# A change to a kernel

A Trainium2 kernel in raw Bass. Each change is traced through the code before it is run; then its result is given, and at the end why.

## The inputs

From the reference program:

~~~python
kernel_name = 'mk_flamingo_gated_d1_seqx_r2_6e1307'
~~~

The reference program's inputs, by name, type and shape:

~~~text
x: float32 [4, 1024, 2048]
ctx_4096: float32 [4, 64, 2048]
g_xattn: float32 [1]
g_ffn: float32 [1]
L0_xattn_Wq: float32 [2048, 2048]
L0_xattn_bq: float32 [2048]
L0_xattn_Wk: float32 [2048, 2048]
L0_xattn_bk: float32 [2048]
L0_ffn_Wq: float32 [64, 2048]
L0_ffn_Wr: float32 [48, 64]
L0_ffn_aux_keys: float32 [512, 64]
L0_ffn_aux_values: float32 [512, 2048]
L0_ffn_Wvd: float32 [128, 2048]
L0_ffn_Wvu: float32 [2048, 128]
L0_ffn_Wu1: float32 [512, 2048]
L0_ffn_bu1: float32 [512]
L0_ffn_Wu2: float32 [1, 512]
L0_ffn_bu2: float32 [1]
L0_ffn_gate_w1: float32 []
L0_ffn_gate_bias: float32 []
L0_ffn_log_rel: float32 [512]
~~~

## The kernel

This version passes the check below. Parts that the changes do not touch are left out, as marked.

~~~python
from contextlib import ExitStack
import concourse.bass as bass
from concourse import mybir
P = 128
D = 2048
KC = D // P
BATCH, SEQ, NCTX = 4, 1024, 64
TILES = BATCH * SEQ // P
PAIRS = TILES // 2
CR = BATCH * NCTX
HU = 512
BOT, RDIM, NSLOT, VB, TOPK = 64, 48, 512, 128, 8
QN = 512
QUADS, LANES = 4, 32
WQ_RING = 3
GROUPS = KC // 4
# ... lines 17 to 34 left out
def f32(ap):
    return ap.bitcast(F32)
def past(engine, sem, n):
    if not (isinstance(n, int) and n <= 0):
        engine.wait_ge(sem, n)
# ... lines 40 to 44 left out
def at(t, i):
    return t[:, bass.ds(i, 1), :].rearrange("p o n -> p (o n)")
class Memory:
    def __init__(self, nc, ctx, tag):
        self.nc, self.ctx, self.tag = nc, ctx, tag
    def sb(self, name, shape, dt=F32):
        return self.ctx.enter_context(self.nc.sbuf_tensor(f"{self.tag}_{name}", shape, dt))
    def ps(self, name, shape=(P, QN), dt=F32):
        return self.ctx.enter_context(self.nc.psum_tensor(f"{self.tag}_{name}", list(shape), dt))
    def sem(self, name):
        return self.ctx.enter_context(self.nc.semaphore(f"{self.tag}_{name}"))
def transpose_group(pe, bank, src, g, ident, rows=P, spread=False):
    for k in range(4):
        c = 4 * g + k
# ... lines 59 to 64 stand in the diff
        rows, T, ctxT, KT = keep["rows"], keep["T"], keep["ctxT"], keep["KT"]
        ident, ones, bias = keep["ident"], keep["ones"], keep["bias_cols"]
        crow = [keep["cent"][:, r * KC // 2:(r + 1) * KC // 2, :].rearrange("p c n -> p (c n)").bitcast(F32)
                for r in range(2)]
        raw = m.sb("bias_rows", [2 * KC, P])
        stats = [m.sb(f"stats{r}", [P, 4, 6]) for r in range(2)]
        mv = [m.sb(f"mv{r}", [P, 2]) for r in range(2)]
        diag = [m.sb(f"diag{r}", [P, P]) for r in range(2)]
        kf = [m.sb(f"key_f32_{u}", [P, CR]) for u in range(2)]
# ... lines 74 to 82 stand in the diff
        rows_in = [m.sem(f"rows_in{u}") for u in range(2)]
        wq_summed, wq_mean = m.sem("wq_summed"), m.sem("wq_mean")
        turned, hi_done, lo_done = m.sem("turned"), m.sem("hi_done"), m.sem("lo_done")
# ... lines 86 to 108 stand in the diff
                    sp.wait_ge(turned, C + GROUPS * (2 * j + u - 1))
                    load(sp, 2 * j + u, u)
            load_wq(sp, io, keep, 0)
            for u in range(2):
                sp.wait_ge(turned, C + GROUPS * (KC + u - 1))
                load_wq(sp, io, keep, u + 1)
        @block.gpsimd
        def _(pool):
            pool.memset(ident[:], 0.0).then_inc(ident_zero, 1)
            pool.memset(ones[:], 1.0).then_inc(ident_done, 1)
            pool.wait_ge(ident_zero, 1)
            pool.affine_select(out=ident[:], in_=ident[:], compare_op=ALU.not_equal, fill=1.0, base=0,
# ... lines 121 to 143 stand in the diff
                    if not first:
                        pe.wait_ge(biased, n - 1)
                    for g in range(GROUPS):
                        pe.wait_ge(lo_done, C + GROUPS * n + g + 1)
                        for c in range(4 * g, 4 * g + 4):
                            ins = split_product(pe, kp[u][:, 0:CR], (T[u][0][:, c, :], T[u][1][:, c, :]),
# ... lines 150 to 167 stand in the diff
        def ctx_part(n, part):
            r, g = n // GROUPS, n % GROUPS
# ... lines 170 to 176 stand in the diff
                                   bank[g][:].rearrange("p (k n) -> p k n", k=4),
                                   ACT.Copy).then_inc(hi_done, 1)
            def key_parts(n, u):
# ... lines 180 to 189 stand in the diff
                        act.wait_ge(wq_mean, 1)
                        wq_high(act, keep, 0).then_inc(next_hi, 1)
            for n in range(C):
# ... lines 193 to 207 stand in the diff
                    dve.tensor_tensor(T[u][1][:, 4 * g:4 * g + 4, :],
                                      bank[g][:].rearrange("p (k n) -> p k n", k=4),
                                      f32(T[u][0][:, 4 * g:4 * g + 4, :]), ALU.subtract).then_inc(lo_done, 1)
            def key_parts(n, u):
                dve.wait_ge(product, n + 1)
                dve.tensor_scalar(kf[u][:], kp[u][:, 0:CR], bias[:, bass.ds(n, 1)], None,
                                  ALU.add).then_inc(biased, 1)
                dve.drain()
                dve.scalar_tensor_tensor(dot[:], kf[u][:], bias[:, bass.ds(KC + n, 1)], dot[:],
                                         ALU.mult, ALU.add).then_inc(dot_done, 1)
                dve.wait_ge(key_hi, n + 1)
                hi = f32(KT[0][:, bass.ds(n, 1), :]).rearrange("p o n -> p (o n)")
                dve.tensor_tensor(KT[1][:, bass.ds(n, 1), :].rearrange("p o n -> p (o n)"), kf[u][:], hi,
                                  ALU.subtract)
            def body(j, last=False):
# ... lines 223 to 228 stand in the diff
                        wq_negative_mean(dve, keep, 0).then_inc(wq_mean, 1)
# ... lines 230 to 242 stand in the diff
                dve.drain()
# ... lines 244 to 257 stand in the diff
                              ATT_SCALE, None, ALU.mult)
def wq_slot(n):
    return (2, 0, 1)[n % WQ_RING]
def load_wq(sp, io, keep, n):
    sp.dma_start(keep["rows"][wq_slot(n)][:], io["Wq"][n * P:(n + 1) * P, :]).then_inc(keep["wq_in"][n % WQ_RING], 16)
def wq_sum(act, keep, n):
    rows = keep["rows"][wq_slot(n)]
    act.wait_ge(keep["wq_in"][n % WQ_RING], 16 * (n // WQ_RING + 1))
    return act.activation(rows[:], rows[:], ACT.Copy, accum_out=keep["wq_sum"][:, n:n + 1])
def wq_negative_mean(dve, keep, n):
    return dve.tensor_scalar(keep["wq_nmean"][:, n:n + 1], keep["wq_sum"][:, n:n + 1], -1.0 / D, None, ALU.mult)
def wq_high(act, keep, n):
    return act.activation(keep["T"][n % 2][0][:].rearrange("p c x -> p (c x)"), keep["rows"][wq_slot(n)][:],
                          ACT.Identity, bias=keep["wq_nmean"][:, n:n + 1])
def wq_low(dve, keep, n):
    hi, lo = (t[:].rearrange("p c x -> p (c x)") for t in keep["T"][n % 2])
    return dve.scalar_tensor_tensor(lo, keep["rows"][wq_slot(n)][:], keep["wq_nmean"][:, n:n + 1], f32(hi),
                                    ALU.add, ALU.subtract)
def score_weights_block(nc, io, scr, keep):
    with ExitStack() as ctx:
        m = Memory(nc, ctx, "sw")
# ... lines 279 to 285 stand in the diff
        out_hi, out_lo = m.sem("out_hi"), m.sem("out_lo")
        block = ctx.enter_context(nc.Block())
        HALVES = [slice(h * KC // 2, (h + 1) * KC // 2) for h in range(2)]
        @block.sync
        def _(sp):
            load_ffn(sp, io, rows, keep["ffn_in"], 0)
            for n in range(WQ_RING, KC):
                if n > WQ_RING:
                    sp.wait_ge(lo_done, n - WQ_RING)
                load_wq(sp, io, keep, n)
            for n in range(1, FFN_RING):
                sp.wait_ge(lo_done, KC - FFN_RING + n)
                load_ffn(sp, io, rows, keep["ffn_in"], n)
            for k in range(KC // 4):
                sp.wait_ge(out_lo, 2 * k + 2)
                for part in range(2):
                    sp.dma_start(scr["mt"][part].rearrange("(c p) n -> p c n", p=P)[:, 4 * k:4 * k + 4, :],
                                 f32(out[part][:, 4 * k:4 * k + 4, :])).then_inc(keep["mt_out"], 16)
# ... lines 304 to 312 stand in the diff
                    pool.dma_start(scr["cent"][part].rearrange("(p c) n -> p c n", c=KC)[:, HALVES[h], :],
                                   f32(ctxT[part][:, HALVES[h], :])).then_inc(keep["cent_out"], 16)
        @block.scalar
        def _(act):
            def row_sum(n):
                wq_sum(act, keep, n).then_inc(row_summed, 1)
            def weights_hi(n):
                act.wait_ge(row_mean, n)
                if n > 1:
                    act.wait_ge(used, n - 1)
                wq_high(act, keep, n).then_inc(hi_done, 1)
            row_sum(1)
            for n in range(1, KC):
# ... lines 326 to 328 left out
                if n == 6:
                    act.wait_ge(summed, 1)
                if n in (6, 7):
                    act.activation(ctxT[0][:, HALVES[n - 6], :], cent[:, HALVES[n - 6], :],
                                   ACT.Copy).then_inc(cent_hi, 1)
            for b in range(KC // 2):
                act.wait_ge(product, b + 1)
                act.activation(out[0][:, 2 * b:2 * b + 2, :], bank[b][:].rearrange("p (c n) -> p c n", c=2),
                               ACT.Copy).then_inc(out_hi, 1)
        @block.vector
        def _(dve):
# ... lines 340 to 342 left out
            def weights_lo(n):
                dve.wait_ge(hi_done, n)
                wq_low(dve, keep, n).then_inc(lo_done, 1)
            row_mean_of(1)
            for n in range(1, KC):
# ... lines 348 to 350 left out
                if n in (6, 7):
                    dve.wait_ge(cent_hi, n - 5)
                    dve.tensor_tensor(ctxT[1][:, HALVES[n - 6], :], cent[:, HALVES[n - 6], :],
                                      f32(ctxT[0][:, HALVES[n - 6], :]), ALU.subtract).then_inc(cent_lo, 1)
            for b in range(KC // 2):
                dve.wait_ge(out_hi, b + 1)
                dve.tensor_tensor(out[1][:, 2 * b:2 * b + 2, :], bank[b][:].rearrange("p (c n) -> p c n", c=2),
                                  f32(out[0][:, 2 * b:2 * b + 2, :]), ALU.subtract).then_inc(out_lo, 1)
        @block.tensor
        def _(pe):
            def step(n, u, first=False, last=False):
                hi, lo = T[u]
                if not first:
                    pe.wait_ge(lo_done, n)
                for c in range(KC):
# ... lines 366 to 368 left out
                    if last and c % 2 == 1:
                        ins.then_inc(product, 1)
# ... lines 371 to 388 left out
def load_ffn(sp, io, rows, sems, n):
    (src, r), u = ffn_jobs(io)[n], ffn_buffer(n)
# ... lines 391 to 393 left out
    else:
        sp.dma_start(rows[u][0:r, :], src).then_inc(sems[u], 16)
def ffn_block(nc, io, scr, keep):
    with ExitStack() as ctx:
        m = Memory(nc, ctx, "fw")
        ident, W = keep["ident"], keep["weights"]
        rows = keep["rows"]
# ... lines 401 to 411 left out
        bank = [m.ps(f"bank{i}") for i in range(GROUPS)]
        ps_av, ps_small, ps_rk, ps_g = m.ps("av"), m.ps("small"), m.ps("rk"), m.ps("g")
        rows_in = keep["ffn_in"]
        small_in, late_in, wvu_stored = m.sem("small_in"), m.sem("late_in"), m.sem("wvu_stored")
        turned, hi_done, lo_done = m.sem("turned"), m.sem("hi_done"), m.sem("lo_done")
        product, av_out, av_turned, av_kept = m.sem("product"), m.sem("av_out"), m.sem("av_turned"), m.sem("av_kept")
        keys_turned, keys_out, wr_turned, wr_out = (m.sem("keys_turned"), m.sem("keys_out"),
                                                    m.sem("wr_turned"), m.sem("wr_out"))
        wr2_done, ak2_done = m.sem("wr2_done"), m.sem("ak2_done")
        rk_ready, rk_out, g_ready = m.sem("rk_ready"), m.sem("rk_out"), m.sem("g_ready")
        slot_f32, slot_hi = m.sem("slot_f32"), m.sem("slot_hi")
        rs1, rs2, q2s = keep["rs1"], keep["rs2"], keep["q2s"]
        row_sum, row_nmean = m.sb("row_sum", [P, 1]), m.sb("row_nmean", [P, 1])
        centred = m.sem("centred")
        block = ctx.enter_context(nc.Block())
# ... lines 427 to 432 left out
        jobs = [(r, dst) for (_, r), dst in zip(ffn_jobs(io), targets)]
        @block.sync
        def _(sp):
            sp.dma_start(wr[:], io["Wr"]).then_inc(small_in, 16)
            sp.dma_start(ak[:], io["aux_keys"].rearrange("(t p) b -> p t b", p=P)).then_inc(small_in, 16)
            for half in range(2):
                sp.dma_start(logr[BOT:BOT + 2, half * NSLOT:(half + 1) * NSLOT],
                             io["log_rel"].rearrange("(a n) -> a n", a=1).broadcast_to([2, NSLOT])
                             ).then_inc(small_in, 16)
            for n in range(FFN_RING, len(jobs)):
                sp.wait_ge(turned, GROUPS * (n - FFN_RING + 1))
                load_ffn(sp, io, rows, rows_in, n)
            for n in ("bu1", "wu2"):
                sp.dma_start(keep[n][:], io[n].rearrange("(a n) -> a n", a=1).broadcast_to([P, HU])
# ... lines 447 to 456 stand in the diff
            def turn_values(k):
                pe.wait_ge(av_out, k + 1)
                if k:
                    pe.wait_ge(av_kept, k)
                for t in range(2):
                    ins = pe.transpose(ps_rk[:, t * P:(t + 1) * P], avT[:, t * P:(t + 1) * P], ident[:])
                ins.then_inc(av_turned, 1)
            for n, (r, _) in enumerate(jobs):
                if n in CENTRED_JOBS:
                    pe.wait_ge(centred, CENTRED_JOBS.index(n) + 1)
                else:
                    pe.wait_ge(rows_in[ffn_buffer(n)], 16 * (n // FFN_RING + 1))
                for g in range(GROUPS):
                    if n:
                        pe.wait_ge(lo_done, GROUPS * (n - 1) + g + 1)
                    transpose_group(pe, bank[g], rows[ffn_buffer(n)], g, ident, r,
                                    n in CENTRED_JOBS).then_inc(turned, 1)
                if n in PRODUCTS:
                    pe.wait_ge(lo_done, GROUPS * n)
# ... lines 476 to 478 left out
                    ins.then_inc(product, 1)
                if n - 1 in PRODUCTS:
                    turn_values(PRODUCTS.index(n - 1))
                if n == 2:
                    pe.wait_ge(small_in, 16 * 4)
                    for t in range(4):
                        ins = pe.transpose(ps_small[0:BOT, t * P:(t + 1) * P], ak[:, t, :], ident[:])
                    ins.then_inc(keys_turned, 1)
                    pe.transpose(ps_g[0:BOT, 0:RDIM], wr[:], ident[0:RDIM, 0:RDIM]).then_inc(wr_turned, 1)
# ... lines 488 to 502 left out
        def _(act):
            def centre(n):
                own, r = rows[ffn_buffer(n)], jobs[n][0]
                act.wait_ge(rows_in[ffn_buffer(n)], 16 * (n // FFN_RING + 1))
                act.activation(own[0:r, :], own[0:r, :], ACT.Copy, accum_out=row_sum[0:r, :])
                act.drain()
                act.activation(row_nmean[0:r, :], row_sum[0:r, :], ACT.Copy, scale=-1.0 / D)
                act.drain()
                act.activation(own[0:r, :], own[0:r, :], ACT.Identity,
                               bias=row_nmean[0:r, 0:1]).then_inc(centred, 1)
            for n, (r, dst) in enumerate(jobs):
# ... lines 514 to 519 left out
                if n == 6:
                    act.wait_ge(product, 1)
                if n == 8:
                    act.wait_ge(product, 2)
                for g in range(GROUPS):
                    act.wait_ge(turned, GROUPS * n + g + 1)
                    act.activation(dst[0][:, 4 * g:4 * g + 4, :],
                                   bank[g][:, 0:4 * r].rearrange("p (k n) -> p k n", k=4),
                                   ACT.Copy).then_inc(hi_done, 1)
                if n == 2:
                    act.wait_ge(small_in, 16 * 4)
                    act.activation(wr2[:, 0:BOT], wr[:], ACT.Copy)
                    act.activation(wr2[:, BOT:2 * BOT], wr[:], ACT.Copy).then_inc(wr2_done, 1)
                    act.activation(ak2[:, :, 0:BOT], ak[:], ACT.Copy, scale=0.125)
                    act.activation(ak2[:, :, BOT:2 * BOT], ak[:], ACT.Copy, scale=0.125).then_inc(ak2_done, 1)
                if n == 7:
# ... lines 536 to 538 left out
                    act.activation(rs2[BOT:BOT + 2, :], logr[BOT:BOT + 2, :], ACT.Copy).then_inc(slot_hi, 1)
        @block.vector
        def _(dve):
            dve.memset(q2s[BOT:BOT + 2, :].bitcast(F32), 1.0)
            for n, (r, dst) in enumerate(jobs):
                if n == CENTRED_JOBS[0]:
                    dve.wait_ge(keep["mt_out"], MT_STORED)
                for g in range(GROUPS):
                    turned_group = bank[g][:, 0:4 * r].rearrange("p (k n) -> p k n", k=4)
                    if n == WVU:
                        dve.wait_ge(turned, GROUPS * n + g + 1)
                        dve.tensor_copy(wvuT[:, 4 * g:4 * g + 4, :], turned_group).then_inc(lo_done, 1)
                    else:
                        dve.wait_ge(hi_done, high_parts(n) + g + 1)
                        dve.tensor_tensor(dst[1][:, 4 * g:4 * g + 4, :], turned_group,
                                          f32(dst[0][:, 4 * g:4 * g + 4, :]), ALU.subtract).then_inc(lo_done, 1)
                if n in PRODUCTS:
                    dve.wait_ge(product, PRODUCTS.index(n) + 1)
# ... lines 557 to 575 left out
                if n == 7:
                    dve.wait_ge(slot_hi, 1)
                    dve.tensor_tensor(rs2[0:BOT, 0:NSLOT], gate2[0:BOT, :], f32(rs1[0:BOT, 0:NSLOT]), ALU.subtract)
                    dve.tensor_tensor(rs2[0:BOT, NSLOT:2 * NSLOT], akT8[0:BOT, :],
                                      f32(rs1[0:BOT, NSLOT:2 * NSLOT]), ALU.subtract)
                    dve.tensor_tensor(rs2[BOT:BOT + 1, :], logr[BOT:BOT + 1, :], f32(rs2[BOT:BOT + 1, :]),
                                      ALU.subtract)
            dve.wait_ge(late_in, 32)
            dve.tensor_scalar(keep["wu2"][:], keep["wu2"][:], 0.5, None, ALU.mult)
# ... lines 585 to 595 stand in the diff
def join_batch_b(sp, scr, done, part, k):
    sp.dma_start(scr["b"][part, :, :, :, k, :],
                 scr[("mt", "cent")[k]][part].rearrange("(p c) (b n) -> p c b n", c=KC, n=NCTX)).then_inc(done, 16)
def load_joined_b(sp, scr, keep, b):
    for part in range(2):
        sp.dma_start(f32(keep["bw"][part][:, :, 0:2 * NCTX]),
                     scr["b"][part, :, :, bass.ds(b, 1), :, :].rearrange("p c o k n -> p c (o k n)")
                     ).then_inc(keep["b_in"], 16)
def load_ctx(sp, scr, keep, b):
    for half in range(2):
        sp.dma_start(f32(keep["ctx_out"][1][half * NCTX:(half + 1) * NCTX, b % 2, :]),
                     scr["ctx"][b * NCTX:(b + 1) * NCTX, :]).then_inc(keep["ctx_in"][b % 2], 16)
def context_high(act, keep, done, b):
    hi, raw = keep["ctx_out"]
    act.wait_ge(keep["ctx_in"][b % 2], 32 * (b // 2 + 1))
    act.activation(hi[:, b % 2, :], f32(raw[:, b % 2, :]), ACT.Copy).then_inc(done, 1)
def context_low(engine, keep, high_done, done, b):
    hi, raw = keep["ctx_out"]
    engine.wait_ge(high_done, b + 1)
    engine.tensor_tensor(raw[:, b % 2, :], f32(raw[:, b % 2, :]), f32(hi[:, b % 2, :]),
                         ALU.subtract).then_inc(done, 1)
def load_batch_b(sp, scr, keep, b):
    for part in range(2):
        for k, name in enumerate(("mt", "cent")):
            sp.dma_start(f32(keep["bw"][part][:, :, k * NCTX:(k + 1) * NCTX]),
                         scr[name][part].rearrange("(p c) n -> p c n", c=KC)[:, :, bass.ds(b * NCTX, NCTX)]
                         ).then_inc(keep["b_in"], 16)
def token_block(nc, io, scr, keep):
    with ExitStack() as ctx:
        m = Memory(nc, ctx, "tk")
        ident = keep["ident"]
        bw, wu, rs1, rs2, av = keep["bw"], keep["wu"], keep["rs1"], keep["rs2"], keep["av"]
        blocks, plain = keep["blocks"], keep["plain"]
# ... lines 629 to 651 left out
        bank = [m.ps(f"bank{i}") for i in range(2)]
        psA, psB = m.ps("hidden_sum"), [m.ps(f"b_sum{u}") for u in range(2)]
        psR, psS, psM = m.ps("router"), m.ps("slots"), m.ps("small")
        cT, tgx = keep["ctxT"], keep["tgx"]
# ... lines 656 to 660 left out
        S = {n: m.sem(n) for n in (
            "cw_product", "cw_padded", "cw_scaled", "cw_high", "cw_low", "cw_stored", "cw_in", "joined", "turned", "x_hi",
            "x_lo", "b_sum", "c_sum",
            "row_sum", "mean", "squares", "rstd1", "neg_scores", "exp", "att", "att_turned", "att_hi", "att_lo",
# ... lines 665 to 669 left out
        mean, var, rstd, learned = (keep["stats"][:, :, k] for k in range(4))
        v = {n: hw[:, k * TILES:(k + 1) * TILES] for k, n in enumerate(names)}
        total, rowsum, half_bu2 = (hw[:, len(names) * TILES + k:len(names) * TILES + k + 1] for k in range(3))
        ps_total = psA
        b_in = keep["b_in"]
        block = ctx.enter_context(nc.Block())
        G = GROUPS
        def load_batch_cw(sp, b):
            for half in range(2):
                sp.dma_start(f32(cw1[half * NCTX:(half + 1) * NCTX, :]),
                             scr["cw"][0, bass.ds(b * NCTX, NCTX), :]).then_inc(S["cw_in"], 16)
# ... lines 681 to 687 stand in the diff
        def _(sp):
            sp.wait_ge(keep["mt_out"], MT_STORED)
            sp.wait_ge(keep["cent_out"], 16 * 4)
            load_batch_b(sp, scr, keep, 0)
            for r in range(2):
                sp.wait_ge(S["cw_low"], r + 1)
                for part, src in ((0, f32(cw_hi[r])), (1, cw_lo[r])):
                    sp.dma_start(scr["cw"][part, r * P:(r + 1) * P, :], src).then_inc(S["cw_stored"], 16)
# ... lines 696 to 698 left out
            for t in range(1, 8):
                load_tile(sp, t)
                if 1 < t < 6:
                    join_batch_b(sp, scr, S["joined"], *divmod(t - 2, 2))
            sp.wait_ge(S["cw_stored"], 64)
            sp.wait_ge(S["joined"], 64)
            with sp.Fori(1, BATCH) as b:
# ... lines 706 to 713 left out
            sp.wait_ge(S["turned"], G * TILES)
# ... lines 715 to 725 left out
        def _(pe):
# ... lines 727 to 738 left out
            def late_query(t):
                pe.wait_ge(S["query"], t + 1)
                past(pe, S["z_out"], t - 1)
                pe.transpose(q_turned_ps, q2, ident[:]).then_inc(S["q_turned"], 1)
# ... lines 743 to 756 left out
            def late_z(t, last=False):
                pe.wait_ge(S["w_out"], t + 1)
                pe.wait_ge(S["q_hi"], t + 1 if last else t + 2)
                pe.wait_ge(S["q_lo"], t + 1 if last else t + 2)
# ... lines 761 to 763 left out
            def tile(t, u, late=True, late_z_too=True, first=False, second=False, j=None):
# ... lines 765 to 785 left out
                pe.transpose(att_turned_ps, att2[u], ident[:]).then_inc(S["att_turned"], 1)
# ... lines 787 to 826 left out
        def _(act):
            def x_hi(t, u, g):
                act.wait_ge(S["turned"], G * t + g + 1)
                act.activation(xT[u][0][:, 4 * g:4 * g + 4, :], bank[g % 2][:].rearrange("p (k n) -> p k n", k=4),
                               ACT.Copy).then_inc(S["x_hi"], 1)
# ... lines 832 to 838 left out
            def late_q_hi(t):
# ... lines 840 to 842 left out
                act.activation(q2s[0:BOT, :], q_turned_ps[0:BOT, :], ACT.Copy).then_inc(S["q_hi"], 1)
            def att_hi(t):
                act.wait_ge(S["att_turned"], t + 1)
                act.activation(attS[:], att_turned_ps, ACT.Copy).then_inc(S["att_hi"], 1)
# ... lines 847 to 849 left out
            def late_w_out(t):
                act.wait_ge(S["w_turned"], t + 1)
                past(act, S["z_sum"], t)
                act.activation(wT, psR[:], ACT.Copy).then_inc(S["w_out"], 1)
# ... lines 854 to 856 left out
            def row_sum(t, u):
                act.wait_ge(keep["plain_in"], 16 * t + 16)
                act.activation(plain[:], plain[:], ACT.Copy, accum_out=rsum[u][:]).then_inc(S["row_sum"], 1)
            def squares(t, u):
                act.wait_ge(S["mean"], t + 1)
# ... lines 862 to 885 left out
            def context_hi(r):
                act.wait_ge(S["cw_scaled"], r + 1)
                act.activation(cw_hi[r], cw[r], ACT.Copy).then_inc(S["cw_high"], 1)
# ... lines 889 to 917 left out
            act.activation(keep["wvu_out"][0], f32(keep["wvu_out"][1]), ACT.Copy).then_inc(keep["wvu_hi"], 1)
# ... lines 919 to 921 left out
        def _(pool):
            def power(out, in_, tmp):
                pool.tensor_tensor(tmp, in_, keep["eps"][:], ALU.add)
                pool.drain()
                return pool.tensor_tensor(out, tmp, keep["minus_half"][:], ALU.pow)
            def first_mean(t, u):
                pool.wait_ge(S["row_sum"], t + 1)
                pool.tensor_tensor(mv[u][:, 0:1], rsum[u][:], keep["inv_d"][:], ALU.mult).then_inc(S["mean"], 1)
            def first_rstd(t, u):
                pool.wait_ge(S["squares"], t + 1)
                pool.tensor_tensor(mv[u][:, 1:2], rsq[u][:], keep["inv_d"][:], ALU.mult)
                pool.drain()
                power(rstd1[u][:], mv[u][:, 1:2], ve1[:]).then_inc(S["rstd1"], 1)
            def late(t, u):
                pool.drain()
# ... lines 937 to 953 left out
            pool.drain()
            pool.memset(keep["inv_d"][:], 1.0 / D)
            pool.drain()
            pool.memset(f32(cw2[NCTX:P, :]), 0.0).then_inc(S["cw_padded"], 1)
            pool.drain()
            pool.memset(keep["eps"][:], EPS).then_inc(S["kept_stats"], 1)
            pool.drain()
# ... lines 961 to 984 left out
        def _(dve):
            def turn_x(t, g):
                dve.transpose(bank[g % 2][:].rearrange("p (c k j) -> p c k j", c=4, j=LANES),
                              blocks[:].rearrange("p (k i c) -> p c k i", k=P // LANES, c=KC)[:, 4 * g:4 * g + 4]
                              ).then_inc(S["turned"], 1)
            def turn_ready(t):
                dve.wait_ge(keep["blocks_in"], 16 * QUADS * (t + 1))
            def x_lo(t, u, g):
                dve.wait_ge(S["x_hi"], G * t + g + 1)
                dve.tensor_tensor(xT[u][1][:, 4 * g:4 * g + 4, :], bank[g % 2][:].rearrange("p (k n) -> p k n", k=4),
                                  f32(xT[u][0][:, 4 * g:4 * g + 4, :]), ALU.subtract).then_inc(S["x_lo"], 1)
            def soft_scores(t, u, batch):
# ... lines 997 to 999 left out
                dve.drain()
# ... lines 1001 to 1003 left out
                dve.drain()
                dve.tensor_reduce(neg_max[:], neg_s, AX.X, ALU.min).then_inc(S["neg_scores"], 1)
            def soft_att(t, u, first):
                dve.wait_ge(S["exp"], t + 1)
                dve.reciprocal(einv[:], esum[:])
                dve.drain()
# ... lines 1010 to 1018 left out
            def late_stats(t, u, batch, first):
# ... lines 1020 to 1022 left out
                dve.tensor_tensor_reduce(junk, psB[u][:, NCTX:2 * NCTX], att2[u][:, 0:NCTX],
                                         keep["cov_scale"][:, 0:1], mvk[u][:, 1:2],
                                         ALU.mult, ALU.add, st2[u][:, 1:2]).then_inc(S["var1"], 1)
                dve.scalar_tensor_tensor(junk2, att2[u][:, 0:NCTX], 1.0, at(keep["mu_scaled"], batch),
                                         ALU.mult, ALU.mult, accum_out=shift[:])
                dve.drain()
                dve.tensor_tensor(st2[u][:, 0:1], shift[:], mvk[u][:, 0:1], ALU.add)
            def late_scale(t, u):
# ... lines 1031 to 1036 left out
                dve.scalar_tensor_tensor(hid[:, UA:HU], psA[:, 0:UB], st2[u][:, 2:3], keep["bu1"][:, UA:HU], ALU.mult,
                                         ALU.add).then_inc(S["hidden"], 1)
            def late_q_lo(t):
                dve.wait_ge(S["q_hi"], t + 1)
                dve.tensor_tensor(qS[BOT:P, :], q_turned_ps[BOT:P, :], f32(qS[BOT:P, :]),
                                  ALU.subtract).then_inc(S["q_lo"], 1)
            def late_poly(t):
                dve.wait_ge(S["square"], t + 1)
                dve.tensor_scalar(act1, act1, 0.044715, 1.0, ALU.mult, ALU.add).then_inc(S["poly"], 1)
            def late_slots(t):
# ... lines 1047 to 1049 left out
                dve.drain()
                dve.match_replace(picked, top8[:], psR[:], PICKED)
                dve.drain()
                dve.tensor_scalar(picked, picked, PICKED, OUT_OF_RANGE, ALU.is_lt, ALU.mult)
                dve.drain()
                dve.tensor_tensor_reduce(ws, psS[:], picked, 1.0, -3.0e38, ALU.add, ALU.max, wmax[:])
                dve.drain()
# ... lines 1057 to 1062 left out
            def late_z(t):
                dve.wait_ge(S["slot_exp"], t + 1)
                dve.reciprocal(winv[:], wsum[:])
                dve.drain()
# ... lines 1067 to 1069 left out
            def gates():
                def op(f, *args, **kw):
                    ins = f(*args, **kw)
                    dve.drain()
# ... lines 1074 to 1079 left out
                dve.tensor_scalar(v["one_plus"], v["ratio"], 1.0, None, ALU.add).then_inc(S["ready"], 1)
                context_low(dve, keep, keep["ctx_hi"], keep["ctx_lo"], 0)
                dve.drain()
# ... lines 1083 to 1090 left out
                dve.tensor_reduce(rowsum, v["log"], AX.X, ALU.add).then_inc(S["log_summed"], 1)
# ... lines 1092 to 1101 left out
                dve.tensor_scalar(v["u"], v["u"], keep["w1"][:, 0:1], keep["gb"][:, 0:1], ALU.mult,
                                  ALU.add).then_inc(S["squashed"], 1)
                dve.wait_ge(keep["wvu_hi"], 1)
                dve.tensor_tensor(keep["wvu_out"][1], f32(keep["wvu_out"][1]), f32(keep["wvu_out"][0]),
                                  ALU.subtract).then_inc(keep["wvu_lo"], 1)
# ... lines 1107 to 1116 left out
            def tile(t, u, j, late=True, late_z_too=True, last=False, first=False, second=False):
# ... lines 1118 to 1140 left out
                if first:
                    x_lo(t + 1, 1 - u, 0)
                    x_lo(t + 1, 1 - u, 1)
                    dve.drain()
# ... lines 1145 to 1165 left out
            def context_lo(r):
                dve.wait_ge(S["cw_high"], r + 1)
                dve.tensor_tensor(cw_lo[r], cw[r], f32(cw_hi[r]), ALU.subtract).then_inc(S["cw_low"], 1)
# ... lines 1169 to 1175 left out
            for g in range(G):
                x_lo(0, 0, g)
                if g < 2:
                    dve.drain()
# ... lines 1180 to 1201 left out
def output_block(nc, io, scr, keep):
    with ExitStack() as ctx:
        m = Memory(nc, ctx, "ob")
        ident = keep["ident"]
# ... lines 1206 to 1214 left out
        stored = [m.sem(f"stored{s}") for s in range(RING)]
        S = {n: m.sem(n) for n in ("scaled", "turned", "hi", "lo", "affine", "summed", "added")}
# ... lines 1217 to 1220 left out
        def _(sp):
            for s in (RING - 2, RING - 1):
                load_x(sp, io, x, x_in, s, s)
            for t in range(RING, TILES):
                b, k = divmod(t, PER_BATCH)
                if k == PER_BATCH - 1 and b + 1 < BATCH:
                    sp.wait_ge(S["summed"], 4 * PER_BATCH * b)
# ... lines 1228 to 1231 left out
        def _(pe):
            def turn(t, u):
                pe.wait_ge(S["scaled"], t + 1)
                pe.transpose(turn_ps[u][:, 0:P], az[u][:, 0:P], ident[:])
                pe.transpose(turn_ps[u][:, P:2 * P], az[u][:, P:2 * P], ident[:]).then_inc(S["turned"], 1)
            def chunk(t, u, n, b):
# ... lines 1238 to 1242 left out
                split_product(pe, po[n][:], (azT[u][:, P:2 * P], zl[u]), (wvu[0][:, cols], wvu[1][:, cols]),
                              False, True).then_inc(S["summed"], 1)
# ... lines 1245 to 1255 left out
        def _(act):
            def hi(t, u):
                act.wait_ge(S["turned"], t + 1)
                act.activation(azT[u], turn_ps[u][:, 0:2 * P], ACT.Copy).then_inc(S["hi"], 1)
# ... lines 1260 to 1279 left out
        def _(dve):
# ... lines 1281 to 1286 left out
            def lo(t, u):
# ... lines 1288 to 1290 left out
                dve.tensor_tensor(zl[u], turn_ps[u][:, P:2 * P], f32(azT[u][:, P:2 * P]),
                                  ALU.subtract).then_inc(S["lo"], 1)
            def add(t, s, n):
                dve.wait_ge(S["summed"], 4 * t + n + 1)
# ... lines 1295 to 1297 left out
                dve.tensor_tensor(x[s][:, cols], x[s][:, cols], po[n][:], ALU.add).then_inc(S["added"], 1)
            scale(0, 0)
            lo(0, 0)
            for t in range(TILES):
# ... lines 1302 to 1309 left out
                add(t, s, 3)
                b, k = divmod(t, PER_BATCH)
                if k == 5 and b + 1 < BATCH:
                    context_low(dve, keep, keep["ctx_hi"], keep["ctx_lo"], b + 1)
def gated_cross_attention_and_memory(nc, io):
    scr = {
        "mt": nc.dram_tensor("scratch_mt", [2, D, CR], F32).ap(),
        "cent": nc.dram_tensor("scratch_centred", [2, D, CR], F32).ap(),
        "b": nc.dram_tensor("scratch_b", [2, P, KC, BATCH, 2, NCTX], F32).ap(),
        "cw": nc.dram_tensor("scratch_cw", [2, CR, CWN], F32).ap(),
        "ctx": nc.dram_tensor("scratch_ctx", [CR, D], F32).ap(),
        "wvu": nc.dram_tensor("scratch_wvu", [P, D], F32).ap(),
    }
    with ExitStack() as outer:
        m = Memory(nc, outer, "k")
        keep = {
            "ident": m.sb("ident", [P, P]), "ones": m.sb("ones", [P, P]),
# ... lines 1327 to 1330 left out
            "rows": [m.sb(f"rows{u}", [P, D]) for u in range(FFN_RING)],
            "Z": [m.sb(f"turned{i}", [P, KC * CR], F32R) for i in range(2)],
        }
        way_out = m.sb("way_out", [P, 2 * CWN], F32R)
        keep["out_rows"] = keep["rows"][2:] + keep["rows"][:2]
        keep["blocks"], keep["plain"] = keep["rows"][2:]
        keep["cw_hi"] = [way_out[:, r * CWN:(r + 1) * CWN] for r in range(2)]
        keep["ctxT"] = [z[:].rearrange("p (c n) -> p c n", n=CR) for z in keep["Z"]]
        for n in ("tgx", "tgf", "w1", "gb", "bu2", "minus_half", "inv_d", "eps", "cov_scale"):
            keep[n] = m.sb(n, [P, 1])
        for n in ("f_x", "f_0", "f_att", "f_z"):
            keep[n] = m.sb(n, [P, TILES])
        for n in ("ctx_hi", "ctx_lo", "ctx_stored", "cent_out", "b_in", "wvu_in", "wvu_hi", "wvu_lo",
                  "mt_out", "blocks_in", "plain_in"):
            keep[n] = m.sem(n)
        for n, count in (("wq_in", WQ_RING), ("ffn_in", FFN_RING), ("ctx_in", 2),
                         ("out_x_in", OUT_RING)):
            keep[n] = [m.sem(f"{n}{i}") for i in range(count)]
# ... lines 1349 to 1354 stand in the diff
            keep["mt_low"] = m.sb("mt_low", [P, KC, CR], F32R)
            keep["KT"].append(m.sb("KT1", [P, KC, CR], F32R))
            keep["T"][0].append(m.sb("T01", [P, KC, P], F32R))
            keep["T"][1] += [m.sb(f"T1{i}", [P, KC, P], F32R) for i in range(2)]
            keep["wq_sum"], keep["wq_nmean"] = m.sb("wq_sum", [P, KC]), m.sb("wq_nmean", [P, KC])
            keys_block(nc, io, scr, keep)
            score_weights_block(nc, io, scr, keep)
        with ExitStack() as second:
            own = keep["out_rows"] if "out_rows" in keep else keep["rows"]
# ... lines 1364 to 1371 left out
            W = keep["weights"] = [m.sb(f"weights{i}", [P, KC * (BW + UB)], F32R) for i in range(2)]
# ... lines 1373 to 1386 left out
_INS = {"x": "x", "ctx_4096": "ctx", "g_xattn": "g_xattn", "g_ffn": "g_ffn", "L0_xattn_Wq": "Wq",
        "L0_xattn_bq": "bq", "L0_xattn_Wk": "Wk", "L0_xattn_bk": "bk", "L0_ffn_Wq": "fWq", "L0_ffn_Wr": "Wr",
# ... lines 1389 to 1392 left out
_SHAPES = {"x": (BATCH * SEQ, D), "ctx": (CR, D), "g_xattn": (1, 1), "g_ffn": (1, 1), "bu2": (1, 1),
# ... lines 1394 to 1400 left out
    arrays, io = {}, {}
# ... lines 1402 to 1406 left out
        io[short] = nc.dram_tensor(f"in_{short}_dram", a.shape, _mybir.dt.from_np(a.dtype), kind="ExternalInput").ap()
# ... lines 1408 to 1411 left out
~~~

## The check

Each version is built for the chip and then run in the instruction-level simulator with its race detector on. The run must end, and the outputs must be finite and agree with the reference within bounds. A version can fail by a data race, a semaphore race, a deadlock, NaN or inf, wrong values, a read of memory that it has not written, or a refusal by the build. The simulator fills memory that was never written with NaN and refuses most reads of bytes that still belong to an earlier tile. The race detector takes semaphore waits and drains, with what follows from them, as order. Queue order serves between TensorE's matmuls and transposes, except in the row-tile case below; on another engine it does not order a compute instruction's write after an earlier compute instruction's read, whatever the distance. It also counts as data races, when nothing orders them, two engines on one PSUM bank and 32-partition quadrant, reads included; two matmuls from different row tiles of one tiling mode into one bank and quadrant; and two Pool instructions in which different Q7 cores both read or both write the same 16 partitions, the cores being counted from each operand's start partition. A wait on an engine's compute instruction covers its earlier compute instructions. Most reads of SBUF or PSUM bytes last written under another tensor's name are refused, padding included.

## Change 1, to the kernel above

~~~diff
--- before.py
+++ after.py
@@ -59,6 +59,14 @@
         part = slice(c, D, KC) if spread else slice(c * P, (c + 1) * P)
         ins = pe.transpose(bank[:, k * rows:(k + 1) * rows], src[0:rows, part], ident[0:rows, 0:rows])
     return ins
+def load_in_blocks(sp, src, n, dst, done):
+    view = src.rearrange("(t k j) (q f) -> t q j k f", k=P // LANES, j=LANES, q=QUADS)
+    for q in range(QUADS):
+        sp.dma_start(dst[q * LANES:(q + 1) * LANES, :].rearrange("j (k f) -> j k f", f=QN),
+                     view[bass.ds(n, 1), q].rearrange("o j k f -> (o j) k f")).then_inc(done, 16)
+def turn_blocks(dve, bank, src, g):
+    return dve.transpose(bank[:].rearrange("p (c k j) -> p c k j", c=4, j=LANES),
+                         src[:].rearrange("p (k c i) -> p c k i", k=P // LANES, i=LANES)[:, 4 * g:4 * g + 4])
 def keys_block(nc, io, scr, keep):
     with ExitStack() as ctx:
         m = Memory(nc, ctx, "ky")
@@ -74,9 +82,11 @@
         dot = m.sb("bq_dot", [P, CR])
         bank = [m.ps(f"bank{i}") for i in range(GROUPS)]
         kp = [m.ps(f"keys{u}") for u in range(2)]
+        plain_ps = m.ps("plain")
         ps_small = m.ps("small")
         ps_row, ps_mu, ps_bias = ps_small[:, 0:CR], ps_small[:, CR:2 * CR], ps_small[:, 0:2 * KC]
-        quarters_in, rest_in = m.sem("quarters_in"), m.sem("rest_in")
+        blocks_in, crow_in, plain_turned, plain_out = (m.sem(n) for n in ("blocks_in", "crow_in", "plain_turned",
+                                                                          "plain_out"))
         small_in, ident_zero, ident_done = m.sem("small_in"), m.sem("ident_zero"), m.sem("ident_done")
         diag_done, mu_ready, bias_turned = m.sem("diag_done"), m.sem("mu_ready"), m.sem("bias_turned")
         gates_ready, next_hi = m.sem("gates_ready"), m.sem("next_hi")
@@ -86,23 +96,23 @@
         product, biased, key_hi = m.sem("product"), m.sem("biased"), m.sem("key_hi")
         dot_done, row_done = m.sem("dot_done"), m.sem("row_done")
         block = ctx.enter_context(nc.Block())
-        wk = io["Wk"].rearrange("(t p) d -> t p d", p=P)
         C = 2 * GROUPS
         def load(sp, n, u):
-            sp.dma_start(rows[u][:], wk[bass.ds(n, 1)].rearrange("o p d -> p (o d)")).then_inc(rows_in[u], 16)
+            load_in_blocks(sp, io["Wk"], n, rows[u], rows_in[u])
         @block.sync
         def _(sp):
-            for g in range(GROUPS):
-                sp.dma_start(crow[0][:, g * QN:(g + 1) * QN],
-                             io["ctx"][0:P, g * QN:(g + 1) * QN]).then_inc(quarters_in, 16)
-            sp.dma_start(crow[1], io["ctx"][P:2 * P, :]).then_inc(rest_in, 16)
-            load(sp, 0, 0)
+            for r in range(2):
+                load_in_blocks(sp, io["ctx"], r, rows[2 + r], blocks_in)
+                if r == 0:
+                    load(sp, 0, 0)
+            load(sp, 1, 1)
             sp.dma_start(raw[0:KC, :], io["bk"].rearrange("(c p) -> c p", p=P)).then_inc(small_in, 16)
             sp.dma_start(raw[KC:2 * KC, :], io["bq"].rearrange("(c p) -> c p", p=P)).then_inc(small_in, 16)
             for dst, src in (("tgx", "g_xattn"), ("tgf", "g_ffn"), ("w1", "gate_w1"), ("gb", "gate_bias"),
                              ("bu2", "bu2")):
                 sp.dma_start(keep[dst][:], io[src].broadcast_to([P, 1])).then_inc(small_in, 16)
-            load(sp, 1, 1)
+            for r in range(2):
+                sp.dma_start(crow[r], io["ctx"][r * P:(r + 1) * P, :]).then_inc(crow_in, 16)
             sp.dma_start(scr["ctx"], io["ctx"]).then_inc(keep["ctx_stored"], 16)
             with sp.Fori(1, KC // 2) as j:
                 for u in range(2):
@@ -121,23 +131,10 @@
                                pattern=[[-1, P]], channel_multiplier=1).then_inc(ident_done, 1)
         @block.tensor
         def _(pe):
-            pe.wait_ge(ident_done, 2)
-            for n in range(C):
-                if n == 0:
-                    pe.wait_ge(quarters_in, 16 * GROUPS)
-                if n == GROUPS:
-                    pe.wait_ge(rest_in, 16)
-                if n >= GROUPS:
-                    pe.wait_ge(lo_done, n - GROUPS + 1)
-                transpose_group(pe, bank[n % GROUPS], crow[n // GROUPS], n % GROUPS, ident,
-                                spread=True).then_inc(turned, 1)
-            for g in range(GROUPS):
-                if g == 0:
-                    pe.wait_ge(rows_in[0], 16)
-                pe.wait_ge(lo_done, C + g - GROUPS + 1)
-                transpose_group(pe, bank[g], rows[0], g, ident, spread=True).then_inc(turned, 1)
-            pe.wait_ge(small_in, 16 * 7)
-            pe.transpose(ps_bias[:, 0:2 * KC], raw[:], ident[0:2 * KC, 0:2 * KC]).then_inc(bias_turned, 1)
+            def plain_turn(n):
+                if n:
+                    pe.wait_ge(plain_out, n)
+                transpose_group(pe, plain_ps, crow[n // GROUPS], n % GROUPS, ident, spread=True).then_inc(plain_turned, 1)
             def body(j, first=False, last=False):
                 for u in range(2):
                     n = 2 * j + u
@@ -150,18 +147,19 @@
                                                 (ctxT[0][:, c, :], ctxT[1][:, c, :]), c == 0, c == KC - 1)
                         if g == GROUPS - 1:
                             ins.then_inc(product, 1)
-                        if last and u == 1:
-                            continue
-                        if g == 0:
-                            pe.wait_ge(rows_in[1 - u], 16 * (j + 1 + u))
-                        transpose_group(pe, bank[g], rows[1 - u], g, ident, spread=True).then_inc(turned, 1)
+                        if last:
+                            plain_turn(GROUPS * u + g)
+            pe.wait_ge(ident_done, 2)
+            pe.wait_ge(small_in, 16 * 7)
+            pe.transpose(ps_bias[:, 0:2 * KC], raw[:], ident[0:2 * KC, 0:2 * KC]).then_inc(bias_turned, 1)
             body(0, first=True)
+            with pe.Fori(1, KC // 2 - 1) as j:
+                body(j)
             pe.wait_ge(diag_done, 2)
             for r in range(2):
                 ins = pe.matmul(ps_mu[:, r * P:(r + 1) * P], ones[:], diag[r][:], start=True, stop=True)
             ins.then_inc(mu_ready, 1)
-            with pe.Fori(1, KC // 2 - 1) as j:
-                body(j)
+            pe.wait_ge(crow_in, 32)
             body(KC // 2 - 1, last=True)
             pe.wait_ge(dot_done, KC)
             pe.matmul(ps_row[:, 0:CR], ones[:], dot[:], start=True, stop=True).then_inc(row_done, 1)
@@ -170,7 +168,14 @@
             return ctxT[part][:, 4 * g:4 * g + 4, r * P:(r + 1) * P]
         @block.scalar
         def _(act):
-            def parts_hi(n, u):
+            def plain_copy(n):
+                act.wait_ge(plain_turned, n + 1)
+                r, g = divmod(n, GROUPS)
+                act.activation(keep["ctx_plain"][:, 4 * g:4 * g + 4, r * P:(r + 1) * P],
+                               plain_ps[:].rearrange("p (k n) -> p k n", k=4), ACT.Copy).then_inc(plain_out, 1)
+            def parts_hi(n, u, first=False):
+                if not first:
+                    act.wait_ge(product, n - 1)
                 for g in range(GROUPS):
                     act.wait_ge(turned, C + GROUPS * n + g + 1)
                     act.activation(T[u][0][:, 4 * g:4 * g + 4, :],
@@ -180,10 +185,13 @@
                 act.wait_ge(biased, n + 1)
                 act.activation(KT[0][:, bass.ds(n, 1), :].rearrange("p o n -> p (o n)"), kf[u][:],
                                ACT.Copy).then_inc(key_hi, 1)
-            def body(j, last=False):
+            def body(j, first=False, last=False):
                 for u in range(2):
                     if not (last and u == 1):
-                        parts_hi(2 * j + u + 1, 1 - u)
+                        parts_hi(2 * j + u + 1, 1 - u, first and u == 0)
+                    if last:
+                        for g in range(GROUPS):
+                            plain_copy(GROUPS * u + g)
                     key_parts(2 * j + u, u)
                     if last and u == 0:
                         wq_sum(act, keep, 0).then_inc(wq_summed, 1)
@@ -193,15 +201,23 @@
                 act.wait_ge(turned, n + 1)
                 act.activation(ctx_part(n, 0), bank[n % GROUPS][:].rearrange("p (k n) -> p k n", k=4),
                                ACT.Copy).then_inc(hi_done, 1)
-            parts_hi(0, 0)
+            parts_hi(0, 0, first=True)
             act.wait_ge(small_in, 16 * 7)
             act.activation(keep["tgx"][:], keep["tgx"][:], ACT.Tanh).then_inc(gates_ready, 1)
             act.activation(keep["tgf"][:], keep["tgf"][:], ACT.Tanh).then_inc(gates_ready, 1)
-            with act.Fori(0, KC // 2 - 1) as j:
+            body(0, first=True)
+            with act.Fori(1, KC // 2 - 1) as j:
                 body(j)
             body(KC // 2 - 1, last=True)
         @block.vector
         def _(dve):
+            def turn(src, n):
+                for g in range(GROUPS):
+                    turn_blocks(dve, bank[g], src, g).then_inc(turned, 1)
+            def turn_weights(j, u):
+                dve.wait_ge(rows_in[u], 16 * QUADS * (j + 1))
+                dve.drain()
+                turn(rows[u], 2 * j + u)
             def parts_lo(n, u):
                 for g in range(GROUPS):
                     dve.wait_ge(hi_done, C + GROUPS * n + g + 1)
@@ -223,6 +239,8 @@
                 for u in range(2):
                     if not (last and u == 1):
                         parts_lo(2 * j + u + 1, 1 - u)
+                    if not last:
+                        turn_weights(j + 1, u)
                     key_parts(2 * j + u, u)
                     if last and u == 0:
                         dve.wait_ge(wq_summed, 1)
@@ -230,13 +248,23 @@
                         dve.wait_ge(next_hi, 1)
                         wq_low(dve, keep, 0)
             dve.memset(dot[:], 0.0)
-            for n in range(C):
-                dve.wait_ge(hi_done, n + 1)
-                dve.tensor_tensor(ctx_part(n, 1), bank[n % GROUPS][:].rearrange("p (k n) -> p k n", k=4),
-                                  f32(ctx_part(n, 0)), ALU.subtract).then_inc(lo_done, 1)
+            for r in range(2):
+                dve.wait_ge(blocks_in, 16 * QUADS * (r + 1))
+                if r:
+                    dve.drain()
+                turn(rows[2 + r], r)
+                for n in range(GROUPS * r, GROUPS * r + GROUPS):
+                    dve.wait_ge(hi_done, n + 1)
+                    dve.tensor_tensor(ctx_part(n, 1), bank[n % GROUPS][:].rearrange("p (k n) -> p k n", k=4),
+                                      f32(ctx_part(n, 0)), ALU.subtract).then_inc(lo_done, 1)
+            turn_weights(0, 0)
             parts_lo(0, 0)
+            turn_weights(0, 1)
             dve.wait_ge(bias_turned, 1)
             dve.tensor_copy(bias[:], ps_bias[:, 0:2 * KC])
+            dve.drain()
+            body(0)
+            dve.wait_ge(crow_in, 32)
             for r in range(2):
                 for k in range(4):
                     dve.bn_stats(stats[r][:, k, :], crow[r][:, k * QN:(k + 1) * QN])
@@ -244,14 +272,13 @@
                 dve.bn_aggr(mv[r][:], stats[r][:])
                 dve.drain()
                 dve.tensor_scalar(diag[r][:], ident[:], mv[r][:, 0:1], None, ALU.mult).then_inc(diag_done, 1)
-            body(0)
+            with dve.Fori(1, KC // 2 - 1) as j:
+                body(j)
             dve.wait_ge(mu_ready, 1)
             dve.tensor_copy(keep["mu_all"][:], ps_mu[:, 0:CR])
             dve.wait_ge(gates_ready, 2)
             dve.tensor_scalar(keep["mu_scaled"][:].rearrange("p b n -> p (b n)"), ps_mu[:, 0:CR],
                               keep["tgx"][:, 0:1], None, ALU.mult)
-            with dve.Fori(1, KC // 2 - 1) as j:
-                body(j)
             body(KC // 2 - 1, last=True)
             dve.wait_ge(row_done, 1)
             dve.tensor_scalar(keep["bq_rows"][:].rearrange("p b n -> p (b n)"), ps_row[:, 0:CR],
@@ -279,7 +306,7 @@
         rows, T, KT, ctxT = keep["rows"], keep["T"], keep["KT"], keep["ctxT"]
         cent = f32(keep["cent"][:])
         out = [keep["cent"][:], keep["mt_low"][:]]
-        shifted, summed, cent_hi, cent_lo = m.sem("shifted"), m.sem("summed"), m.sem("cent_hi"), m.sem("cent_lo")
+        summed, cent_hi, cent_lo = m.sem("summed"), m.sem("cent_hi"), m.sem("cent_lo")
         bank = [m.ps(f"mt{i}") for i in range(KC // 2)]
         row_summed, row_mean = m.sem("row_summed"), m.sem("row_mean")
         hi_done, lo_done, used, product = m.sem("hi_done"), m.sem("lo_done"), m.sem("used"), m.sem("product")
@@ -304,9 +331,7 @@
         @block.gpsimd
         def _(pool):
             mean = keep["mu_all"][:].unsqueeze(1).broadcast_to([P, KC, CR])
-            pool.tensor_tensor(cent, f32(ctxT[0][:]), mean, ALU.subtract).then_inc(shifted, 1)
-            pool.wait_ge(shifted, 1)
-            pool.tensor_tensor(cent, cent, f32(ctxT[1][:]), ALU.add).then_inc(summed, 1)
+            pool.tensor_tensor(cent, keep["ctx_plain"], mean, ALU.subtract).then_inc(summed, 1)
             for h in range(2):
                 pool.wait_ge(cent_lo, h + 1)
                 for part in range(2):
@@ -447,10 +472,13 @@
                              ).then_inc(late_in, 16)
             sp.wait_ge(lo_done, GROUPS * (WVU + 1))
             sp.dma_start(scr["wvu"], wvuT.rearrange("p c n -> p (c n)")).then_inc(wvu_stored, 16)
-            for u, load in ((2, load_blocks), (3, load_rows)):
+            for u in (2, 3):
                 last = max(n for n in range(len(jobs)) if ffn_buffer(n) == u)
                 sp.wait_ge(turned, GROUPS * (last + 1))
-                load(sp, io, keep, 0)
+                if u == 2:
+                    load_in_blocks(sp, io["x"], 0, keep["blocks"], keep["blocks_in"])
+                else:
+                    load_rows(sp, io, keep, 0)
             sp.wait_ge(wvu_stored, 16)
         @block.tensor
         def _(pe):
@@ -585,11 +613,6 @@
 def load_x(sp, io, rows, sems, t, u):
     sp.dma_start(rows[u][:], io["x"].rearrange("(t p) d -> t p d", p=P)[bass.ds(t, 1)].rearrange("o p d -> p (o d)")
                  ).then_inc(sems[u], 16)
-def load_blocks(sp, io, keep, t):
-    view = io["x"].rearrange("(t k j) (q f) -> t q j k f", k=P // LANES, j=LANES, q=QUADS)
-    for q in range(QUADS):
-        sp.dma_start(keep["blocks"][q * LANES:(q + 1) * LANES, :].rearrange("j (k f) -> j k f", f=QN),
-                     view[bass.ds(t, 1), q].rearrange("o j k f -> (o j) k f")).then_inc(keep["blocks_in"], 16)
 def load_rows(sp, io, keep, t):
     sp.dma_start(keep["plain"][:], io["x"].rearrange("(t p) d -> t p d", p=P)[bass.ds(t, 1)]
                  .rearrange("o p d -> p (o d)")).then_inc(keep["plain_in"], 16)
@@ -681,7 +704,7 @@
             sp.dma_start(f32(cw2[0:NCTX, :]), scr["cw"][1, bass.ds(b * NCTX, NCTX), :]).then_inc(S["cw_in"], 16)
         def load_tile(sp, t):
             sp.wait_ge(S["turned"], G * t)
-            load_blocks(sp, io, keep, t)
+            load_in_blocks(sp, io["x"], t, keep["blocks"], keep["blocks_in"])
             sp.wait_ge(S["squares"], t)
             load_rows(sp, io, keep, t)
         @block.sync
@@ -1349,6 +1372,7 @@
         with ExitStack() as first:
             m = Memory(nc, first, "a")
             keep["cent"] = m.sb("cent", [P, KC, CR], F32R)
+            keep["ctx_plain"] = keep["z"][:].rearrange("p (c k) v -> p c (k v)", k=2)
             keep["KT"] = [m.sb("KT0", [P, KC, CR], F32R)]
             keep["T"] = [[m.sb("T00", [P, KC, P], F32R)], []]
             m.sb("filler", [P, KC * (BW + UB) - 2 * KC * CR - KC * P])
~~~

### Trace

1. The hunks, in order:
   - `load_in_blocks` and `turn_blocks` are added: four DMAs of 32 partitions, and a VectorE 32x32 transpose into a bank.
   - PSUM gains `plain_ps`. Semaphores `blocks_in`, `crow_in`, `plain_turned`, `plain_out` replace `quarters_in`, `rest_in`.
   - SP loads context into `rows[2]`, `rows[3]` on `blocks_in`, weights in blocks on `rows_in[u]`, and `crow` later on `crow_in`.
   - PE loses the context and weight transposes and gains `plain_turn`. The mean matmuls move after the loop.
   - ACT gains `plain_copy` and `act.wait_ge(product, n - 1)`.
   - DVE gains `turn` and `turn_weights`. The statistics move after `body(0)`.
   - The score block's Pool sum becomes one subtraction from `ctx_plain`.
   - The ffn and token loads call the shared loader.
   - `ctx_plain` is a view of `keep["z"]`.

2. Layout. The loader puts row 32k+j, feature 512q+f, at partition 32q+j, free position 512k+f. `turn_blocks` reads that free axis as (k, c, i) and writes (c, k, j), so partition 32q+i of chunk c holds feature 512q+32c+i for row 32k+j. Context and Wk use the same mapping, so the key product contracts matching features. `load_batch_b` needs centred context as "(p c) n", feature 16p+c. Is that broken by the new order? `plain_turn` passes `spread=True`, part `slice(c, D, KC)`, giving 16p+c in `ctx_plain`, and the score block rewrites `ctxT` from `cent`. That closes it.

3. `ctx_plain`: group n = 4r+g writes chunks 4g to 4g+3, columns 128r to 128r+127. Over n = 0..7 all 16 chunks and 256 columns are written before the next block. The view's size needs `z` to hold 4096 words per partition. The definition of `z` is left out. Pool reads and writes SBUF only.

4. PSUM: `bank` 4, `kp` 2, `plain_ps` 1, `ps_small` 1 make 8 banks, which the 16 KiB per partition holds exactly. `plain_turn(n)` waits `plain_out` at n, and `plain_copy(n)` waits `plain_turned` at n+1. PE and ACT therefore alternate on that bank.

5. The four banks. Can a VectorE transpose overwrite what ACT or DVE still reads? For context r=1, `hi_done` has been waited to 4 and `dve.drain()` stands before `turn`. For weights, `turn_weights(j+1, u)` follows `parts_lo(2j+u+1)`, whose waits reach that tile's last `hi_done`, and then drains. A middle trip, j=3, u=0: tile 7's low parts are read, then tile 8 is turned. This closes.

6. `T` buffers. Tile n overwrites those of n-2, so `product` must be n-1, and `parts_hi` waits exactly that. Tiles 0 and 1 have no earlier user and pass `first`. DVE's low parts wait on `hi_done`, after that same wait.

7. Weight loads. `rows_in[u]` gains 64 per load, and DVE waits 64(j+1). SP reloads `rows[u]` for tile n only at `turned` >= C+4(n-1), which means tile n-2 was turned. Tile 2: 8+4=12, reached after tile 0's four turns. Thus only one load is in flight on each `rows_in[u]`.

8. Context loads. SP runs `load_in_blocks(sp, io["ctx"], r, rows[2 + r], blocks_in)` for r=0, then `load(sp, 0, 0)`, then r=1. There is no wait between. Each call does four `.then_inc(done, 16)` on the one `blocks_in`, so eight increments totalling 128 can be in flight together. DVE's first wait is `dve.wait_ge(blocks_in, 16 * QUADS * (r + 1))`, which is 64.

9. Can 64 be met without all of `rows[2]`? The order of issue is rows[2] quadrants 0..3, rows[0] quadrants 0..3, rows[3] quadrants 0..3. If three rows[2] DMAs and one rows[3] DMA finish, the value is 64 while one quadrant of rows[2] is missing. The Trainium skill's DMA page says that completion is not FIFO per issuing engine, and that two DMAs in flight sharing one semaphore can let a wait pass before the earlier one has landed. The separating `load(sp, 0, 0)` adds distance, not order.

10. Does another wait stand before the read? `dve.memset(dot[:], 0.0)` precedes, and `turn(rows[2 + r], r)` comes immediately after the 64 wait. Nothing else orders `rows[2]`. The second wait, 128, is the total and is sound. The removed code kept `quarters_in` for the first row group and `rest_in` for the second, each waited to its total.

11. `crow_in` is waited at 32, its total, by both DVE and PE. `small_in` is waited at 112, the total of seven. `ident` reaches DVE's `diag` through `bias_turned`, since PE waits `ident_done` first.

12. `ps_small`: bias is transposed, then copied by DVE, then `ps_mu` is written after `diag_done` 2, which comes later on DVE than that copy. `ps_row` waits `dot_done` at KC, after DVE's reads of `ps_mu`. No collision appears.

13. Deadlock, in the last trip j=7: ACT's `parts_hi(15)` needs `product` 14 and tile 15's turns, made in DVE's j=6. PE does tile 14 with plain groups 0..3 while ACT copies them, then ACT runs `key_parts(14)`. PE's tile 15 waits `lo_done` for 15 and `biased` 14, both reachable. At `mu_ready` PE needs only `diag_done`, given before DVE's loop. No cycle appears.

14. `rows[2]` is later refilled by `load_wq(0)`. SP has by then waited `turned` beyond the context turns. The ffn and token calls carry the same arguments as the removed `load_blocks`, and SP waits `turned` before each reload.

15. Weighing: layout, banks, counts of the other semaphores and liveness all close. The remaining fault is the partial wait of 64 on `blocks_in`, which eight unordered increments can meet. It exists on every schedule, because SP issues both loads with no wait. It also leaves the read of `rows[2]` unordered, but the ambiguity lies in the wait itself and is met first. The forecast is a semaphore race at DVE's first `blocks_in` wait.

Verdict before the run: it fails with a semaphore race (chance of passing: 13 in 100).

### Result

The version failed with a semaphore race.

~~~text
SemaphoreRace: DVE (I-707) waits for semaphore $128 ky_blocks_in >= 64, which can be met by SP (I-52) (incremented it to 16), SP (I-53) (incremented it to 32), SP (I-54) (incremented it to 48), SP (I-55) (incremented it to 64) and also by SP (I-60) (incremented it to 80), SP (I-61) (incremented it to 96), SP (I-62) (incremented it to 112), SP (I-63) (incremented it to 128): on hardware the wait may pass after either.
~~~

## Trying a fix

Steps 8 to 10 of the trace found this fault: DVE (I-707) waits for 64, SP (I-52) to (I-55) load `rows[2]`, and SP (I-60) to (I-63) load `rows[3]` on the same `blocks_in`. The repair gives each of the two loads its own count.

~~~diff
--- before.py
+++ after.py
@@ -86,6 +86,6 @@
         ps_small = m.ps("small")
         ps_row, ps_mu, ps_bias = ps_small[:, 0:CR], ps_small[:, CR:2 * CR], ps_small[:, 0:2 * KC]
-        blocks_in, crow_in, plain_turned, plain_out = (m.sem(n) for n in ("blocks_in", "crow_in", "plain_turned",
-                                                                          "plain_out"))
+        blocks_in = [m.sem(f"blocks_in{r}") for r in range(2)]
+        crow_in, plain_turned, plain_out = (m.sem(n) for n in ("crow_in", "plain_turned", "plain_out"))
         small_in, ident_zero, ident_done = m.sem("small_in"), m.sem("ident_zero"), m.sem("ident_done")
         diag_done, mu_ready, bias_turned = m.sem("diag_done"), m.sem("mu_ready"), m.sem("bias_turned")
@@ -103,5 +103,5 @@
         def _(sp):
             for r in range(2):
-                load_in_blocks(sp, io["ctx"], r, rows[2 + r], blocks_in)
+                load_in_blocks(sp, io["ctx"], r, rows[2 + r], blocks_in[r])
                 if r == 0:
                     load(sp, 0, 0)
@@ -250,5 +250,5 @@
             dve.memset(dot[:], 0.0)
             for r in range(2):
-                dve.wait_ge(blocks_in, 16 * QUADS * (r + 1))
+                dve.wait_ge(blocks_in[r], 16 * QUADS)
                 if r:
                     dve.drain()
~~~

Each of the two semaphores receives four increments of 16, so its wait for 64 is the total and no other DMA can stand in for a missing quadrant. Both loads stay in flight together. The block takes one semaphore more, which could only matter near the limit. The waits on `rows_in[u]`, `crow_in` and `small_in` count whole totals. The main risk is a fault behind the first one, in the view of `z`, whose definition is left out. Chance of passing: 87 in 100.

The patched version passed the check.

The run confirms that the fault is gone in the simulator; the patched version was not run on a chip. The patch cures it and gives up no overlap, at the cost of one semaphore. The forecast's "count whole totals" is false of `rows_in[u]`: DVE's waits are partial, 64(j+1), and are safe because SP's `turned` waits hold back each reload. No other printed place needs mending.

## Why change 1 failed

A wait for at least a count is sound when each increment it did not count is ordered after the wait, or after the increments that it counted. The second context load had neither order. The Trainium skill's DMA page says the same of a chip: completion is not FIFO per issuing engine, so stale bytes of `rows[2]` are possible there. Before the change, `quarters_in` and `rest_in` were apart, each waited at its total (64 and 16).

The trace in hindsight. The forecast was right, and steps 8 to 10 decided it. Step 3 rested on the left-out definition of `z`, and the patched version's pass settles that for the simulator.

Step 14 holds on a recount: SP's waits on `turned` start at C + 4 = 12, against 8 context turns.

The second doubt in step 15, the unordered read of `rows[2]`, has the same cause and is gone in the patched version. Its pass also settles for the simulator the doubts on banks, liveness and layout in steps 2 to 7 and 11 to 14.

To carry over. When a load is split into several DMAs and repeated for a second buffer, check whether both sets can be in flight on one semaphore while a wait asks for less than their total. If they can, give each buffer its own semaphore, or order the second set after the wait or after the increments that it counts. A wait below the total is sound where the later increments are so ordered, as on `rows_in[u]`.
